# A change to a kernel

A Trainium2 kernel in raw Bass. Each change is traced through the code before it is run; then its result is given, and at the end why.

## The kernel

This version passes the check below. Parts that the changes do not touch are left out, as marked.

~~~python
from contextlib import ExitStack
import concourse.bass as bass
from concourse import mybir
ALU = mybir.AluOpType
ACT = mybir.ActivationFunctionType
AX = mybir.AxisListType
F32 = mybir.dt.float32
BF16 = mybir.dt.bfloat16
F32R = mybir.dt.float32r
I32 = mybir.dt.int32
U32 = mybir.dt.uint32
LN_EPS = 1e-5
# ... lines 13 to 20 left out
def fusion_program(nc, x, txt, ln1_g, ln1_b, w_patch, b_patch, ln2_g, ln2_b, cls_token, pos_emb,
                   w_attn, w_proj, gate_w, w1, b1, w2, b2, out):
    B, C, HH, _ = x.shape
    S, E = txt.shape[1:]
    PS = 16
    G = HH // PS
    T = 1 + G * G + S
# ... lines 28 to 30 left out
    EC = E // 128
    H, DK = 16, E // 16
    X, _, F = w1.shape
    FC = F // 128
    SLOT = 128
# ... lines 36 to 38 left out
    RES = E
    NOBODY = 1 << 20
    RING = 4
# ... lines 42 to 47 stand in the diff
    with ExitStack() as ctx:
        def sb(name, shape, dt=F32):
            return ctx.enter_context(nc.sbuf_tensor(name, shape, dt))
        def sem(name):
            return ctx.enter_context(nc.semaphore(name))
# ... lines 53 to 57 left out
        rows = rows_room[0:T, 0:B * E].rearrange("p (b n) -> p b n", b=B)
        w2_last = rows_room[:, 0:FC * E].rearrange("p (c d) -> p c d", c=FC)
        def carver(room):
            taken = [0]
            def carve(width):
                taken[0] += width
                assert taken[0] <= room.shape[1]
                return room[:, taken[0] - width:taken[0]]
            return carve
        carve = carver(experts[:, 3:X, :].rearrange("p e n -> p (e n)"))
        px = carve(C * PS * HH).rearrange("p (c n) -> p c n", c=C)[0:R]
        pxn = carve(2 * PD).rearrange("p (s n) -> p s n", s=2)[0:R]
        w_patch_sb = carve(PC * E).rearrange("p (c e) -> p c e", c=PC)
# ... lines 71 to 78 stand in the diff
        pxT = carve(2 * PC * R).rearrange("p (s c r) -> p s c r", s=2, c=PC)
        pz = carve(2 * E).rearrange("p (s n) -> p s n", s=2)[0:R]
        b_patch_sb = carve(E)[0:1]
        ones_row = carve(R)[0:1]
        ln2_g_bc = carve(E)[0:R]
        ln2_b_bc = carve(E)[0:R]
        pos_bc = carve(G * E).rearrange("p (w n) -> p w n", w=G)[0:R]
        cls_pos = carve(2 * E).rearrange("p (s n) -> p s n", s=2)[0:1]
# ... lines 87 to 94 stand in the diff
        carve = carver(work[:, :])
        in_slot = carve(B * SLOT // 2).bitcast(BF16).rearrange("p (b s) -> p b s", b=B)[0:T]
        tagged = carve(B * (2 + PIECES) * NBLK // 2).bitcast(BF16)\
            .rearrange("p (b f k) -> p b f k", b=B, f=2 + PIECES)[0:T]
        carve = carver(work[:, :])
# ... lines 100 to 102 left out
        blk_in = carve(RING * 2 * E).rearrange("p (s n) -> p s n", s=RING)
        act_up = sb("act_up", [128, FC, SLOT], F32R)
# ... lines 105 to 114 stand in the diff
        b2_bc = attn_w[:, 0:X * E].rearrange("p (x e) -> p x e", x=X)
        gate_sb = sb("gate_sb", [128, EC, X])
        b1T = sb("b1T", [128, X * FC])
        ident = sb("ident", [128, 128])
        ident_bf = sb("ident_bf", [T, T], BF16)
        mask_bf = sb("mask_bf", [T, HG, T], BF16)
# ... lines 121 to 126 stand in the diff
        px_six = sb("px_six", [R, G, C, 6])
        pz_six = sb("pz_six", [R, G, 6])
# ... lines 129 to 133 left out
        six2 = sb("six2", [T, 2, 6])
        mv1 = sb("mv1", [T, B, 2])
# ... lines 136 to 143 stand in the diff
        lsum = sb("lsum", [T, B])
        lkey = sb("lkey", [T, B, X])
        lfirst = sb("lfirst", [T, B])
        chosen = sb("chosen", [T, B, X])
# ... lines 148 to 175 left out
        bank = [ctx.enter_context(nc.psum_tensor(f"bank{i}", [128, 512], F32)) for i in range(8)]
# ... lines 177 to 187 left out
        st_x2 = [sem("st_x2_0"), sem("st_x2_1")]
        ld_blk = [sem(f"ld_blk{s}") for s in range(RING)]
        ld_b2 = sem("ld_b2")
        st_out = [sem("st_out0"), sem("st_out1")]
# ... lines 192 to 198 stand in the diff
        px_T = sem("px_T")
        px_Tcopied = sem("px_Tcopied")
# ... lines 201 to 203 left out
        pz_normed = sem("pz_normed")
# ... lines 205 to 216 left out
        xn_scaled = sem("xn_scaled")
        xn_ready = sem("xn_ready")
# ... lines 219 to 228 stand in the diff
        max_done = sem("max_done")
        shifted = sem("shifted")
        exp_done = sem("exp_done")
        pT_ps = sem("pT_ps")
        pT_copied = sem("pT_copied")
# ... lines 234 to 241 stand in the diff
        ln2_stats = sem("ln2_stats")
        ln2_pool = sem("ln2_pool")
        ln2_rstd = sem("ln2_rstd")
        x2n_ready = sem("x2n_ready")
        x2T_ps = sem("x2T_ps")
        x2T_copied = sem("x2T_copied")
        logit_ps = sem("logit_ps")
        logit_kept = sem("logit_kept")
# ... lines 250 to 276 left out
        LN1_EARLY, PEELED = 2, 4
        later = -(-(B - 2 * LN1_EARLY) // PEELED)
        LN1_GROUPS = [range(2 * n, 2 * n + 2) for n in range(LN1_EARLY)] + \
            [range(n, min(n + later, B)) for n in range(2 * LN1_EARLY, B, later)]
        PATCH_LOADS = 16 * (3 * (PC // C) + 1)
        def attention_steps(eng, step):
            for s in range(PEELED):
                step(s, s % 2)
# ... lines 285 to 296 stand in the diff
                                     tags[:, :, first:last].unsqueeze(3).to_broadcast(shape), ALU.mult)
        def proj_scale(eng, w):
            z = pz[:, w % 2, :]
            eng.wait_ge(pz_normed, w + 1)
            eng.tensor_tensor(z, z, ln2_g_bc, ALU.mult).then_inc(pz_scaled, 1)
            eng.wait_ge(pz_scaled, w + 1)
# ... lines 303 to 314 stand in the diff
        @block.sync
        def _(sp):
# ... lines 317 to 329 left out
            sp.dma_start(gate_sb[:, :, :], gate_w.rearrange("(k p) x -> p k x", p=128)).then_inc(ld_const, 16)
            sp.dma_start(b1_nat[:, :], b1.rearrange("x (c p) -> (x c) p", p=128)).then_inc(ld_const, 16)
            sp.dma_start(rows[T - S:T, :, :], txt.rearrange("b s e -> s b e")).then_inc(ld_txt, 16)
            sp.wait_ge(cls_done, 1)
            sp.dma_start(rows[0:1, :, :], cls_pos[:, 0:1, :].to_broadcast([1, B, E])).then_inc(ld_txt, 16)
# ... lines 335 to 362 left out
        def _(pool):
# ... lines 364 to 398 left out
            pool.iota(tags[:, :, 1], pattern=[[0, B]], base=0, channel_multiplier=1,
                      allow_small_or_imprecise_dtypes=True).then_inc(pool_const, 1)
            def rstd(mv, rs, chain, base):
                n, m, _ = mv.shape
                pool.tensor_tensor(rs[:, :, 1], mv[:, :, 1], eps[0:n, 0:m], ALU.add).then_inc(chain, 1)
                pool.wait_ge(chain, base + 1)
                pool.tensor_tensor(rs[:, :, 0], rs[:, :, 1], minus_half[0:n, 0:m], ALU.pow).then_inc(chain, 1)
                pool.wait_ge(chain, base + 2)
                return pool.tensor_tensor(rs[:, :, 1], mv[:, :, 0], rs[:, :, 0], ALU.mult)
            def patch_rstd(w):
                pool.wait_ge(px_stats, w + 1)
                rstd(pmv[:, w:w + 1, :], prs[:, w:w + 1, :], px_pool, 2 * w).then_inc(px_rstd, 1)
            patch_rstd(0)
            patch_rstd(1)
            for w in range(G + 2):
                if w >= 2:
                    pool.wait_ge(pz_stats, w - 1)
                    rstd(zmv[:, w - 2:w - 1, :], zrs[:, w - 2:w - 1, :], pz_pool, 2 * (w - 2)).then_inc(pz_rstd, 1)
# ... lines 417 to 424 left out
                if 2 <= w < G + 1:
                    proj_scale(pool, w - 2)
# ... lines 427 to 433 stand in the diff
                rstd(mv1[:, g, :], rs1[:, g, :], ln1_pool, 3 * n).then_inc(ln1_pool, 1)
                pool.wait_ge(ln1_pool, 3 * n + 3)
            def normalise(n, par):
                pool.tensor_tensor(xn[:, par, :], rows[:, n, :],
                                   rs1[:, n, 0:1].to_broadcast([T, E]), ALU.mult).then_inc(xn_scaled, 1)
                pool.wait_ge(xn_scaled, n - 1)
                pool.tensor_tensor(xn[:, par, :], xn[:, par, :],
                                   rs1[:, n, 1:2].to_broadcast([T, E]), ALU.subtract).then_inc(xn_ready, 1)
# ... lines 442 to 460 stand in the diff
                if k >= RING:
                    pool.wait_ge(blk_done, k - RING + 1)
# ... lines 463 to 474 left out
            for par in range(2):
                pool.wait_ge(st_x2[par], 8 * B)
# ... lines 477 to 487 left out
        def _(act):
# ... lines 489 to 498 left out
            act.wait_ge(pool_const, 3)
            act.activation(unused[:, :], eps[0:1, 0:1], ACT.Identity)
            act.wait_ge(ld_patch, PATCH_LOADS)
            def patch_evict(w, par):
# ... lines 503 to 505 left out
                for c in range(PC):
                    src = bank[2 * par + c // 3][:, (c % 3) * R:(c % 3 + 1) * R]
                    ins = act.activation(pxT[:, par, c, :], src, ACT.Identity,
                                         bias=pg[:, 1, c // 2, c % 2:c % 2 + 1],
                                         scale=pg[:, 0, c // 2, c % 2:c % 2 + 1])
                ins.then_inc(px_Tcopied, 1)
            loop_by(2, act, G, patch_evict)
            for n in range(3 * EC + EC):
# ... lines 514 to 516 left out
                act.activation(dst, bank[6][:, 0:EC * 128].rearrange("p (k n) -> p k n", k=EC),
                               ACT.Copy).then_inc(wT_copied, 1)
# ... lines 519 to 586 stand in the diff
                act.activation(lexp[:, part, :], lexp[:, part, :], ACT.Exp).then_inc(l_exp, 1)
            act.activation(unused[:, :], ones_f[0:1, 0:1], ACT.Gelu)
# ... lines 589 to 616 left out
        def _(pe):
# ... lines 618 to 626 left out
            def patch_mm(w, par):
                pe.wait_ge(px_Tcopied, w + 1)
                if not early(w, 2):
                    pe.wait_ge(pz_normed, w - 1)
# ... lines 631 to 653 left out
                ins.then_inc(wT_ps, 1)
            pe.wait_ge(wT_copied, 4 * EC)
# ... lines 656 to 816 stand in the diff
            pe.matmul(bank[4][0:T, last], before[:, :], picks[:, last], start=False, stop=True)
            pe.matmul(bank[5][0:T, last], ones_bf[:, :], picks[:, last], start=False, stop=True).then_inc(rank_ps, 1)
# ... lines 819 to 885 left out
        def _(dve):
            patches = px.rearrange("r c (p w q) -> r c w p q", p=PS, w=G)
            def patch_stats(w):
# ... lines 889 to 894 left out
                dve.bn_aggr(pmv[:, w, :], px_six[:, w, :, :]).then_inc(px_stats, 1)
            def patch_norm(w):
# ... lines 897 to 899 left out
                dve.tensor_scalar(pxn[:, w % 2, :].rearrange("r (c p q) -> r c p q", c=C, p=PS),
                                  patches[:, :, w], prs[:, w, 0:1], prs[:, w, 1:2],
                                  ALU.mult, ALU.subtract).then_inc(px_norm, 1)
            def proj_stats(w):
                dve.wait_ge(pz_ps, w + 1)
                dve.bn_stats(pz_six[:, w, :], bank[4 + w % 2][0:R, 0:E]).then_inc(pz_chain, 1)
                dve.wait_ge(pz_chain, w + 1)
                dve.bn_aggr(zmv[:, w, :], pz_six[:, w, :]).then_inc(pz_stats, 1)
            def proj_norm(w):
                dve.wait_ge(pz_rstd, w + 1)
                if w >= 2:
# ... lines 911 to 916 stand in the diff
                if w < G:
# ... lines 918 to 931 left out
            dve.wait_ge(ld_tok, 16 * G)
            def ln1_statistics(n):
                entries = LN1_GROUPS[n]
                for b in entries:
                    ins = dve.bn_stats(six1[:, b, :], rows[:, b, :])
                ins.then_inc(ln1_chain, 1)
                dve.wait_ge(ln1_chain, n + 1)
                for b in entries:
                    ins = dve.bn_aggr(mv1[:, b, :], six1[:, b, :])
                ins.then_inc(ln1_stats, 1)
# ... lines 942 to 944 left out
            for b in LN1_GROUPS[0]:
                dve.tensor_scalar(xn[:, b, :], rows[:, b, :], rs1[:, b, 0:1], rs1[:, b, 1:2],
                                  ALU.mult, ALU.subtract).then_inc(xn_ready, 1)
            steps = [0]
            def then(*results):
                for ins in results:
# ... lines 951 to 963 stand in the diff
                then(dve.tensor_reduce(lfirst[:, first:last], key, AX.X, ALU.min))
                then(dve.tensor_tensor(pick, key, lfirst[:, first:last].unsqueeze(2).to_broadcast([T, n, X]),
                                       ALU.is_equal))
                if first:
# ... lines 968 to 1028 stand in the diff
                    subtract_largest(1)
# ... lines 1030 to 1054 stand in the diff
            dve.wait_ge(rank_ps, 1)
# ... lines 1056 to 1146 left out
            first = {}
# ... lines 1148 to 1164 left out
            last = {}
# ... lines 1166 to 1176 left out
def kernel(**inputs):
# ... lines 1178 to 1190 left out
    shape = (images, tokens, inputs["txt"].shape[2])
# ... lines 1192 to 1195 left out
~~~

## The check

Each version is built for the chip and then run in the instruction-level simulator with its race detector on. The run must end, and the outputs must be finite and agree with the reference within bounds. A version can fail by a data race, a semaphore race, a deadlock, NaN or inf, wrong values, a read of memory that it has not written, or a refusal by the build. The simulator fills memory that was never written with NaN and refuses most reads of bytes that still belong to an earlier tile. The race detector takes semaphore waits and drains, with what follows from them, as order. Queue order serves between TensorE's matmuls and transposes, except in the row-tile case below; on another engine it does not order a compute instruction's write after an earlier compute instruction's read, whatever the distance. It also counts as data races, when nothing orders them, two engines on one PSUM bank and 32-partition quadrant, reads included; two matmuls from different row tiles of one tiling mode into one bank and quadrant; and two Pool instructions in which different Q7 cores both read or both write the same 16 partitions, the cores being counted from each operand's start partition. A wait on an engine's compute instruction covers its earlier compute instructions. Most reads of SBUF or PSUM bytes last written under another tensor's name are refused, padding included.

## Change 1, to the kernel above

~~~diff
--- before.py
+++ after.py
@@ -42,6 +42,7 @@
     PIECES = 3
     HG = 4
     NG = H // HG
+    PAIRS = 4
     token_rows = nc.dram_tensor("token_rows", [B * T, 2 * E], F32)
     patch_rows = nc.dram_tensor("patch_rows", [G, R, E], F32)
     out_rows = out.rearrange("b t d -> (b t) d")
@@ -71,8 +72,8 @@
         w_nat = carve(4 * EC * E).rearrange("p (n e) -> p n e", n=4 * EC)
         b1_nat = carve(128)[0:X * FC]
         carve = carver(w1_ring[:, :, :].rearrange("p s n -> p (s n)"))
-        probs = carve(2 * H * T).rearrange("p (s h t) -> p s h t", s=2, h=H)[0:T]
-        probsT = carve(H * T).rearrange("p (h t) -> p h t", h=H)[0:T]
+        probs = carve(H * T).rearrange("p (j i t) -> p j i t", j=PAIRS, i=HG)[0:T]
+        probsT = carve(H * T).rearrange("p (j c v t) -> p j c v t", j=PAIRS, c=EC, v=2)[0:T]
         WORK = 5120
         work = sb("work", [128, WORK])
         carve = carver(work[:, :])
@@ -87,8 +88,10 @@
         carve = carver(work[:, :])
         xn = carve(2 * E).rearrange("p (s n) -> p s n", s=2)[0:T]
         xnT = carve(2 * EC * T).rearrange("p (s k t) -> p s k t", s=2, k=EC)
-        v_aug = carve(2 * H * (DK + 1)).rearrange("p (s h d) -> p s h d", s=2, h=H)[0:T]
-        o_sb = carve(E)[0:T]
+        v_pad = carve(2 * H * 2 * DK).rearrange("p (s g u d) -> p s g u d", s=2, g=H // 2, u=4)[0:T]
+        q_sb = carve(EC * T).rearrange("p (c t) -> p c t", c=EC)
+        k_pair = carve(2 * EC * T).rearrange("p (c v t) -> p c v t", c=EC, v=2)
+        rsum = carve(EC * T)
         oT = carve(EC * T).rearrange("p (k t) -> p k t", k=EC)
         x2 = carve(4 * E).rearrange("p (s n) -> p s n", s=2)[0:T]
         x2T = carve(EC * T).rearrange("p (k t) -> p k t", k=EC)
@@ -105,10 +108,6 @@
         act_low = sb("act_low", [128, FC, SLOT], F32R)
         w2_up = sb("w2_up", [128, FC, E], F32R)
         w2_low = sb("w2_low", [128, FC, E], F32R)
-        qk_up, qk_low = [v[:, :, :].rearrange("p c t -> p (c t)")[:, 0:2 * EC * T]
-                         .rearrange("p (n k t) -> p n k t", n=2, k=EC) for v in (act_up, act_low)]
-        heads_up, heads_low = [v[:, :, :].rearrange("p c e -> p (c e)")[:, 0:H * T]
-                               .rearrange("p (k h t) -> p k h t", k=EC, h=H // EC) for v in (w2_up, w2_low)]
         attn_w = sb("attn_w", [128, EC * 3 * E + EC * E])
         w_attnT = attn_w[:, 0:EC * 3 * E].rearrange("p (k n) -> p k n", k=EC)
         w_projT = attn_w[:, EC * 3 * E:].rearrange("p (k n) -> p k n", k=EC)
@@ -121,6 +120,8 @@
         before = sb("before", [T, T], BF16)
         ones_bf = sb("ones_bf", [T, T], BF16)
         head_of = sb("head_of", [128, H // EC])
+        in_pair = sb("in_pair", [128, 2])
+        ones_pair = sb("ones_pair", [T, 2, 2 * DK])
         minus_half = sb("minus_half", [128, B])
         eps = sb("eps", [128, B])
         pg = sb("pg", [128, 2, C, PC // C])
@@ -136,8 +137,7 @@
         rs1 = sb("rs1", [T, B, 2])
         mv2 = sb("mv2", [T, 2, 2])
         rs2 = sb("rs2", [T, 2, 2])
-        smax = sb("smax", [T, 2, H])
-        rsum = sb("rsum", [T, H])
+        smax = sb("smax", [T, PAIRS, HG])
         logits = sb("logits", [T, B, X])
         lmax = sb("lmax", [T, B])
         lexp = sb("lexp", [T, B, X])
@@ -192,7 +192,9 @@
         pool_const = sem("pool_const")
         pool_chain = sem("pool_chain")
         cls_done = sem("cls_done")
+        v_zero = sem("v_zero")
         v_ones = sem("v_ones")
+        pairs_known = sem("pairs_known")
         px_stats = sem("px_stats")
         px_rstd = sem("px_rstd")
         px_norm = sem("px_norm")
@@ -219,10 +221,8 @@
         xnT_ps = sem("xnT_ps")
         xnT_copied = sem("xnT_copied")
         qk_ps = sem("qk_ps")
-        qk_upper = sem("qk_upper")
-        qk_split = sem("qk_split")
-        heads_upper = sem("heads_upper")
-        heads_lower = sem("heads_lower")
+        q_copied = sem("q_copied")
+        k_copied = sem("k_copied")
         v_ps = sem("v_ps")
         v_copied = sem("v_copied")
         scores_ps = sem("scores_ps")
@@ -234,8 +234,6 @@
         pv_ps = sem("pv_ps")
         rsum_done = sem("rsum_done")
         o_done = sem("o_done")
-        oT_ps = sem("oT_ps")
-        oT_copied = sem("oT_copied")
         proj_ps = sem("proj_ps")
         resid_done = sem("resid_done")
         ln2_chain = sem("ln2_chain")
@@ -285,12 +283,8 @@
             with eng.Fori(2, B // 2 - 1) as i:
                 step(2 * i, 0)
                 step(2 * i + 1, 1)
-            for s in range(B - 2, B + 3):
+            for s in range(B - 2, B + 2):
                 step(s, s % 2)
-        def side_by_side(eng, heads, qk, c):
-            shape = [128, H // EC, T]
-            return eng.tensor_tensor(heads[:, c, :, :], qk[:, 1, c, :].bitcast(F32).unsqueeze(1).to_broadcast(shape),
-                                     head_of[:, :].unsqueeze(2).to_broadcast(shape), ALU.mult)
         def tag(eng, first, last):
             shape = [T, B, last - first, NBLK]
             return eng.tensor_tensor(tagged[:, :, first:last, :], in_blk[:, :, :].unsqueeze(2).to_broadcast(shape),
@@ -303,12 +297,6 @@
             eng.tensor_tensor(z, z, pos_bc[:, w, :], ALU.add).then_inc(pz_done, 1)
         def entry(n):
             return n if not isinstance(n, int) or 0 <= n < B else None
-        def probsT_bank(b, g):
-            return bank[2 + g] if closing(b) else bank[6 + g % 2]
-        def logit_bank(r):
-            return bank[7] if closing(r) else bank[1]
-        def closing(b):
-            return isinstance(b, int) and b >= B - 2
         def early(index, least):
             return isinstance(index, int) and index < least
         block = ctx.enter_context(nc.Block())
@@ -427,7 +415,12 @@
             for par in range(2):
                 pool.wait_ge(st_patch[par], 8 * G)
             pool.wait_ge(ld_txt, 32)
-            pool.memset(v_aug[:, :, :, :], 1.0).then_inc(v_ones, 1)
+            pool.memset(v_pad[:, :, :, :, :], 0.0).then_inc(v_zero, 1)
+            pool.memset(ones_pair[:, :, :], 0.0).then_inc(v_zero, 1)
+            pool.wait_ge(v_zero, 2)
+            for v in range(2):
+                ins = pool.memset(ones_pair[:, v, v * DK:(v + 1) * DK], 1.0)
+            ins.then_inc(v_ones, 1)
             def ln1_rstd(n):
                 g = slice(LN1_GROUPS[n].start, LN1_GROUPS[n].stop)
                 pool.wait_ge(ln1_stats, n + 1)
@@ -442,19 +435,15 @@
             for n in range(LN1_EARLY):
                 ln1_rstd(n)
             def attention(s, par):
-                ahead, f, r = entry(s + 2), entry(s), entry(s - 3)
-                if r is not None:
-                    pool.wait_ge(ln2_stats, r + 1)
-                    rstd(mv2[:, 1 - par:2 - par, :], rs2[:, 1 - par:2 - par, :], ln2_pool, 2 * r).then_inc(ln2_rstd, 1)
-                if f is not None:
-                    pool.wait_ge(qk_split, f + 1)
-                    for c in range(EC):
-                        side_by_side(pool, heads_low, qk_low, c).then_inc(heads_lower, 1)
+                ahead, b = entry(s + 2), entry(s - 1)
                 if ahead is not None:
                     pool.wait_ge(xnT_ps, s + 1)
                     normalise(ahead, par)
                 if isinstance(s, int) and s + LN1_EARLY < len(LN1_GROUPS):
                     ln1_rstd(s + LN1_EARLY)
+                if b is not None:
+                    pool.wait_ge(ln2_stats, b + 1)
+                    rstd(mv2[:, 1 - par:2 - par, :], rs2[:, 1 - par:2 - par, :], ln2_pool, 2 * b).then_inc(ln2_rstd, 1)
             attention_steps(pool, attention)
             last_row = pool.to_reg(B * T - 1)
             def load_block(k):
@@ -519,68 +508,77 @@
             act.wait_ge(wT_ps, 4 * EC + 1)
             act.activation(b1T[:, :], bank[6][:, 0:X * FC], ACT.Copy).then_inc(wT_copied, 1)
             act.wait_ge(v_ones, 1)
+            act.wait_ge(pairs_known, 1)
+            A, V, OX = bank[0], bank[1], bank[7]
             def copy_xnT(n, par):
                 act.wait_ge(xnT_ps, n + 1)
                 if not early(n, 2):
                     act.wait_ge(v_ps, n - 1)
-                act.activation(xnT[:, par, :, :], bank[7][:, 0:EC * T].rearrange("p (k t) -> p k t", k=EC),
+                act.activation(xnT[:, par, :, :], OX[:, 0:EC * T].rearrange("p (k t) -> p k t", k=EC),
                                ACT.Copy).then_inc(xnT_copied, 1)
+            def copy_q(n):
+                act.wait_ge(qk_ps, n + 1)
+                if not early(n, 1):
+                    act.wait_ge(scores_ps, NG * n)
+                act.activation(q_sb, A[:, 0:EC * T].rearrange("p (c t) -> p c t", c=EC), ACT.Copy)\
+                   .then_inc(q_copied, 1)
+            def copy_k(n, v):
+                act.activation(k_pair[:, :, v, :], A[:, EC * T:2 * EC * T].rearrange("p (c t) -> p c t", c=EC),
+                               ACT.Identity, scale=in_pair[:, v:v + 1]).then_inc(k_copied, 1)
+            def copy_v(n, par):
+                act.wait_ge(v_ps, n + 1)
+                if not early(n, 2):
+                    act.wait_ge(pv_ps, n - 1)
+                act.activation(v_pad[:, par, :, 0:4:3, :],
+                               V[0:T, 0:E].rearrange("p (g v d) -> p g v d", g=H // 2, v=2), ACT.Copy)\
+                   .then_inc(v_copied, 1)
             copy_xnT(0, 0)
+            copy_q(0)
+            copy_k(0, 0)
+            copy_k(0, 1)
+            copy_v(0, 0)
+            copy_xnT(1, 1)
             def attention(s, par):
-                n, f, e, b, r = entry(s + 1), entry(s), entry(s - 1), entry(s - 2), entry(s - 3)
-                A, BB = bank[0], bank[1]
+                f, n, m, r = entry(s), entry(s + 1), entry(s + 2), entry(s - 2)
                 def copy_pT(g):
-                    act.wait_ge(pT_ps, NG * b + g + 1)
-                    if g == 0 and not early(b, 1):
-                        act.wait_ge(pv_ps, b)
-                    act.activation(probsT[:, HG * g:HG * (g + 1), :],
-                                   probsT_bank(b, g)[0:T, 0:HG * T].rearrange("p (h t) -> p h t", h=HG),
+                    act.wait_ge(pT_ps, NG * f + g + 1)
+                    if g == 0 and not early(f, 1):
+                        act.wait_ge(pv_ps, f)
+                    act.activation(probsT[:, g, :, :, :],
+                                   bank[2 + g][0:T, 0:HG * T].rearrange("p (c v t) -> p c v t", c=EC, v=2),
                                    ACT.Copy).then_inc(pT_copied, 1)
                 def exponentiate(g):
-                    act.wait_ge(shifted, NG * e + g + 1)
-                    p = probs[:, 1 - par, HG * g:HG * (g + 1), :]
-                    act.activation(p, p, ACT.Exp, scale=float(DK) ** -0.5).then_inc(exp_done, 1)
-                if b is not None:
-                    copy_pT(0)
-                    copy_pT(1)
-                if f is not None:
-                    act.wait_ge(qk_ps, f + 1)
-                    if not early(f, 1):
-                        act.wait_ge(scores_ps, NG * f)
-                    act.activation(qk_up, A[:, 0:2 * EC * T].rearrange("p (n k t) -> p n k t", n=2, k=EC),
-                                   ACT.Copy).then_inc(qk_upper, 1)
-                if b is not None:
-                    copy_pT(2)
-                    copy_pT(3)
-                ending = isinstance(e, int) and e == B - 1
-                if e is not None:
-                    for g in range(NG if ending else 2):
-                        exponentiate(g)
-                if n is not None:
-                    copy_xnT(n, 1 - par)
-                if f is not None:
-                    act.wait_ge(v_ps, f + 1)
-                    if not early(f, 2):
-                        act.wait_ge(pv_ps, f - 1)
-                    act.activation(v_aug[:, par, :, 0:DK],
-                                   BB[0:T, 0:E].rearrange("p (h d) -> p h d", h=H), ACT.Copy)\
-                       .then_inc(v_copied, 1)
+                    act.wait_ge(shifted, NG * f + g + 1)
+                    act.activation(probs[:, g, :, :], probs[:, g, :, :], ACT.Exp, scale=float(DK) ** -0.5)\
+                       .then_inc(exp_done, 1)
                 if r is not None:
                     act.wait_ge(x2T_ps, r + 1)
                     if not early(r, 1):
                         act.wait_ge(logit_ps, r)
                     act.activation(x2T[:, :, :], A[:, 0:EC * T].rearrange("p (k t) -> p k t", k=EC),
                                    ACT.Copy).then_inc(x2T_copied, 1)
-                if e is not None and not ending:
+                if f is not None:
+                    exponentiate(0)
+                if n is not None:
+                    copy_v(n, 1 - par)
+                if f is not None:
+                    exponentiate(1)
+                    copy_pT(0)
                     exponentiate(2)
-                if b is not None:
-                    act.wait_ge(oT_ps, b + 1)
-                    if not early(b, 1):
-                        act.wait_ge(proj_ps, b)
-                    act.activation(oT[:, :, :], BB[:, 0:EC * T].rearrange("p (k t) -> p k t", k=EC),
-                                   ACT.Copy).then_inc(oT_copied, 1)
-                if e is not None and not ending:
+                    copy_pT(1)
+                if n is not None:
+                    copy_q(n)
+                if f is not None:
                     exponentiate(3)
+                    copy_pT(2)
+                if n is not None:
+                    copy_k(n, 0)
+                if f is not None:
+                    copy_pT(3)
+                if m is not None:
+                    copy_xnT(m, par)
+                if n is not None:
+                    copy_k(n, 1)
             attention_steps(act, attention)
             for n, part in enumerate((slice(0, B - 1), slice(B - 1, B))):
                 act.wait_ge(l_shifted, n + 1)
@@ -656,161 +654,136 @@
             pe.wait_ge(ld_const, 32)
             pe.transpose(bank[6][:, 0:X * FC], b1_nat[:, :], ident[0:X * FC, 0:X * FC]).then_inc(wT_ps, 1)
             pe.wait_ge(wT_copied, 4 * EC + 1)
+            A, V, O, OX = bank[0], bank[1], bank[6], bank[7]
             def norm_T(n, par):
                 pe.wait_ge(xn_ready, n + 1)
                 for k in range(EC):
-                    ins = pe.transpose(bank[7][:, k * T:(k + 1) * T], xn[:, par, k * 128:(k + 1) * 128],
+                    ins = pe.transpose(OX[:, k * T:(k + 1) * T], xn[:, par, k * 128:(k + 1) * 128],
                                        ident[0:T, 0:T])
                 ins.then_inc(xnT_ps, 1)
-            norm_T(0, 0)
-            pe.wait_ge(px_Tcopied, G)
-            pe.wait_ge(pz_normed, G)
+            def project_qk(n, par):
+                pe.wait_ge(xnT_copied, n + 1)
+                for m in range(2 * EC):
+                    for k in range(EC):
+                        ins = pe.matmul(A[:, m * T:(m + 1) * T], w_attnT[:, k, m * 128:(m + 1) * 128],
+                                        xnT[:, par, k, :], start=(k == 0), stop=(k == EC - 1))
+                ins.then_inc(qk_ps, 1)
+            def project_v(n, par):
+                for k in range(EC):
+                    ins = pe.matmul(V[0:T, 0:E], xnT[:, par, k, :], w_attnT[:, k, 2 * E:3 * E],
+                                    start=(k == 0), stop=(k == EC - 1))
+                ins.then_inc(v_ps, 1)
+            def mask(g):
+                pe.matmul(bank[2 + g][0:T, 0:HG * T], ident_bf[:, :],
+                          mask_bf[:, :, :].rearrange("p h t -> p (h t)"), start=True, stop=False)
             picks = chosen_bf[:, :, :].rearrange("p b x -> p (b x)")
             def early_ranks():
                 pe.wait_ge(chosen_done, 1)
+                pe.wait_ge(pT_copied, NG * B)
                 pe.matmul(bank[4][0:T, 0:B * X], before[:, :], picks, start=True, stop=False)
                 for d in range(1, B):
                     pe.matmul(bank[4][0:T, d * X:B * X], ones_bf[:, :], picks[:, 0:(B - d) * X],
                               start=False, stop=False)
                 pe.matmul(bank[5][0:T, 0:B * X], ones_bf[:, :], picks, start=True, stop=False)\
                   .then_inc(early_ranks_ps, 1)
+            norm_T(0, 0)
+            pe.wait_ge(px_Tcopied, G)
+            pe.wait_ge(pz_normed, G)
+            project_qk(0, 0)
+            project_v(0, 0)
+            norm_T(1, 1)
+            for g in range(NG):
+                mask(g)
+            pe.wait_ge(v_ones, 1)
             def attention(s, par):
-                n, f, b, r = entry(s + 1), entry(s), entry(s - 2), entry(s - 3)
-                A, BB = bank[0], bank[1]
-                def probs_T(g, b=b, par=par):
-                    pe.wait_ge(exp_done, NG * b + g + 1)
-                    if closing(b):
-                        pe.wait_ge(shifted, NG * (B - 1) + g + 1)
-                    elif g >= 2:
-                        pe.wait_ge(pT_copied, NG * b + g - 1)
-                    elif g == 1 and f is not None:
-                        pe.wait_ge(xnT_copied, f + 1)
-                    elif g == 0 and not early(b, 1):
-                        pe.wait_ge(o_done, b)
-                    for j in range(HG):
-                        ins = pe.transpose(probsT_bank(b, g)[0:T, j * T:(j + 1) * T],
-                                           probs[:, par, HG * g + j, :], ident[0:T, 0:T])
+                f, n, m, b, r = entry(s), entry(s + 1), entry(s + 2), entry(s - 1), entry(s - 2)
+                def probs_T(g):
+                    pe.wait_ge(exp_done, NG * f + g + 1)
+                    for i in range(HG):
+                        ins = pe.transpose(bank[2 + g][0:T, i * T:(i + 1) * T], probs[:, g, i, :], ident[0:T, 0:T])
                     ins.then_inc(pT_ps, 1)
-                def weighted_v(g):
-                    if closing(b):
-                        pe.wait_ge(pT_copied, NG * b + g + 1)
-                    for h in range(HG * g, HG * (g + 1)):
-                        ins = pe.matmul(bank[6][0:T, h * (DK + 1):(h + 1) * (DK + 1)], probsT[:, h, :],
-                                        v_aug[:, par, h, :], start=True, stop=True)
-                    if g == NG - 1:
-                        ins.then_inc(pv_ps, 1)
-                def mask(g):
-                    if not early(f, 1):
-                        pe.wait_ge(shifted, NG * (f - 1) + g + 1)
-                    pe.matmul(bank[2 + g][0:T, 0:HG * T], ident_bf[:, :],
-                              mask_bf[:, :, :].rearrange("p h t -> p (h t)"), start=True, stop=False)
-                def scores(g):
-                    c, h = HG * g // (H // EC), HG * g % (H // EC)
-                    pe.wait_ge(heads_lower, EC * f + c + 1)
-                    out = bank[2 + g][0:T, 0:HG * T]
-                    for n, (q, k) in enumerate(((qk_up, heads_up), (qk_low, heads_up), (qk_up, heads_low))):
-                        ins = pe.matmul(out, q[:, 0, c, :], k[:, c, h:h + HG, :].rearrange("p h t -> p (h t)"),
-                                        start=False, stop=(n == 2))
-                    ins.then_inc(scores_ps, 1)
-                fills = isinstance(s, int) and s == B
-                filled_before = isinstance(s, int) and s == B + 1
-                if b is not None and not filled_before:
-                    probs_T(0)
-                    probs_T(1)
-                if f is not None:
-                    pe.wait_ge(xnT_copied, f + 1)
-                    if not early(f, 4):
-                        pe.wait_ge(x2T_copied, f - 3)
-                    elif f >= 1:
-                        pe.wait_ge(qk_split, f)
-                    for m in range(2 * EC):
-                        for k in range(EC):
-                            ins = pe.matmul(A[:, m * T:(m + 1) * T], w_attnT[:, k, m * 128:(m + 1) * 128],
-                                            xnT[:, par, k, :], start=(k == 0), stop=(k == EC - 1))
-                    ins.then_inc(qk_ps, 1)
-                if b is not None and not filled_before:
-                    probs_T(2)
-                    probs_T(3)
-                if f is not None:
-                    if not early(f, 3):
-                        pe.wait_ge(resid_done, f - 2)
-                    elif f >= 1:
-                        pe.wait_ge(v_copied, f)
-                    if not early(f, 4):
-                        pe.wait_ge(logit_kept, f - 3)
+                def next_mask(g):
+                    pe.wait_ge(pT_copied, NG * f + g + 1)
+                    mask(g)
+                if r is not None:
+                    if f is not None:
+                        pe.wait_ge(k_copied, 2 * f + 2)
+                    pe.wait_ge(x2n_ready, r + 1)
                     for k in range(EC):
-                        ins = pe.matmul(BB[0:T, 0:E], xnT[:, par, k, :], w_attnT[:, k, 2 * E:3 * E],
-                                        start=(k == 0), stop=(k == EC - 1))
-                    ins.then_inc(v_ps, 1)
-                    mask(0)
-                    mask(1)
-                if b is not None:
-                    if not closing(b):
-                        pe.wait_ge(pT_copied, NG * (b + 1))
-                    pe.wait_ge(v_copied, b + 1)
-                    weighted_v(0)
-                if f is not None:
-                    mask(2)
-                    mask(3)
-                if b is not None:
-                    weighted_v(1)
-                if n is not None:
-                    norm_T(n, 1 - par)
-                if b is not None:
-                    weighted_v(2)
-                if f is not None:
-                    pe.wait_ge(heads_upper, f + 1)
-                    scores(0)
-                if b is not None:
-                    weighted_v(3)
-                if f is not None:
-                    scores(1)
-                if r is not None:
-                    pe.wait_ge(x2n_ready, r + 1)
-                    if f is None:
-                        pe.wait_ge(x2T_copied, r)
-                    for k in range(EC):
-                        ins = pe.transpose(A[:, k * T:(k + 1) * T], x2[:, 1 - par, k * 128:(k + 1) * 128],
+                        ins = pe.transpose(A[:, k * T:(k + 1) * T], x2[:, par, k * 128:(k + 1) * 128],
                                            ident[0:T, 0:T])
                     ins.then_inc(x2T_ps, 1)
                 if f is not None:
-                    scores(2)
-                if fills:
-                    probs_T(0, b + 1, 1 - par)
-                    probs_T(1, b + 1, 1 - par)
+                    pe.wait_ge(q_copied, f + 1)
+                    pe.wait_ge(k_copied, 2 * f + 2)
+                    for c in range(EC):
+                        for j in range(PAIRS):
+                            rows_j = slice(32 * j, 32 * j + 32)
+                            ins = pe.matmul(bank[2 + j][0:T, c * 2 * T:(c + 1) * 2 * T], q_sb[rows_j, c, :],
+                                            k_pair[rows_j, c, :, :].rearrange("p v t -> p (v t)"),
+                                            start=False, stop=(c == EC - 1))
+                            if c == EC - 1:
+                                ins.then_inc(scores_ps, 1)
+                if r is not None:
+                    pe.wait_ge(x2T_copied, r + 1)
+                    pe.wait_ge(xnT_copied, s + 2 if n is not None else B)
+                    for k in range(EC):
+                        ins = pe.matmul(OX[0:T, E:E + X], x2T[:, k, :], gate_sb[:, k, :],
+                                        start=(k == 0), stop=(k == EC - 1))
+                    ins.then_inc(logit_ps, 1)
+                if n is not None:
+                    project_qk(n, 1 - par)
+                    if r is not None:
+                        pe.wait_ge(resid_done, r + 1)
+                    if f is not None:
+                        pe.wait_ge(v_copied, f + 1)
+                    project_v(n, 1 - par)
+                if f is not None:
+                    probs_T(0)
                 if b is not None:
                     pe.wait_ge(o_done, b + 1)
-                    if f is not None:
-                        pe.wait_ge(v_copied, f + 1)
-                    else:
-                        pe.wait_ge(resid_done, b)
-                        pe.wait_ge(logit_kept, b - 1)
+                    if n is not None:
+                        pe.wait_ge(v_copied, n + 1)
+                    elif r is not None:
+                        pe.wait_ge(resid_done, r + 1)
                     for k in range(EC):
-                        ins = pe.transpose(BB[:, k * T:(k + 1) * T], o_sb[:, k * 128:(k + 1) * 128],
-                                           ident[0:T, 0:T])
-                    ins.then_inc(oT_ps, 1)
-                if f is not None:
-                    scores(3)
-                if fills:
-                    probs_T(2, b + 1, 1 - par)
-                    probs_T(3, b + 1, 1 - par)
-                if b is not None:
-                    pe.wait_ge(oT_copied, b + 1)
-                if r is not None:
-                    pe.wait_ge(x2T_copied, r + 1)
-                    if b is None:
-                        pe.wait_ge(logit_kept, r)
-                    for k in range(EC):
-                        ins = pe.matmul(logit_bank(r)[0:T, E:E + X], x2T[:, k, :], gate_sb[:, k, :],
-                                        start=(k == 0), stop=(k == EC - 1))
-                    ins.then_inc(logit_ps, 1)
-                if b is not None:
-                    for k in range(EC):
-                        ins = pe.matmul(BB[0:T, 0:E], oT[:, k, :], w_projT[:, k, :],
+                        ins = pe.matmul(V[0:T, E:2 * E], oT[:, k, :], w_projT[:, k, :],
                                         start=(k == 0), stop=(k == EC - 1))
                     ins.then_inc(proj_ps, 1)
-                    if isinstance(b, int) and b == B - 1:
-                        early_ranks()
+                if f is not None:
+                    probs_T(1)
+                if m is not None:
+                    if r is not None:
+                        pe.wait_ge(logit_kept, r + 1)
+                    pe.wait_ge(xnT_copied, s + 2)
+                    norm_T(m, par)
+                if f is not None:
+                    probs_T(2)
+                    probs_T(3)
+                    if n is not None:
+                        for g in range(NG - 1):
+                            next_mask(g)
+                    pe.wait_ge(pT_copied, NG * (f + 1))
+                    if b is not None:
+                        pe.wait_ge(o_done, b + 1)
+                    pe.wait_ge(v_copied, f + 1)
+                    for c in range(EC):
+                        for v in range(2):
+                            for j in range(PAIRS):
+                                out = O[32 * j:32 * j + 32, c * T:(c + 1) * T]
+                                pe.matmul(out, v_pad[:, par, PAIRS * c + j, 2 * v:2 * v + 2, :]
+                                          .rearrange("p u d -> p (u d)"), probsT[:, j, c, v, :],
+                                          start=(c == 0 and v == 0), stop=(v == 1), skip_group_check=True)
+                    for v in range(2):
+                        for j in range(PAIRS):
+                            out = O[32 * j:32 * j + 32, EC * T:2 * EC * T]
+                            ins = pe.matmul(out, ones_pair[:, v, :], probsT[:, j, :, v, :],
+                                            start=False, stop=(v == 1), skip_group_check=True)
+                    ins.then_inc(pv_ps, 1)
+                    if n is not None:
+                        next_mask(NG - 1)
+                if b is not None and f is None:
+                    early_ranks()
             attention_steps(pe, attention)
             pe.wait_ge(chosen_done, 2)
             last = slice((B - 1) * X, B * X)
@@ -911,6 +884,9 @@
                     dve.wait_ge(st_patch[w % 2], 16 * (w // 2))
                 dve.tensor_scalar(pz[:, w % 2, :], bank[4 + w % 2][0:R, 0:E], zrs[:, w, 0:1], zrs[:, w, 1:2],
                                   ALU.mult, ALU.subtract).then_inc(pz_normed, 1)
+            dve.wait_ge(pool_const, 8)
+            dve.tensor_reduce(in_pair[:, :], head_of[:, :].rearrange("p (j v) -> p v j", v=2), AX.X, ALU.add)\
+               .then_inc(pairs_known, 1)
             patch_stats(0)
             patch_stats(1)
             for w in range(G + 2):
@@ -951,13 +927,16 @@
                     ins.then_inc(r_chain, 1)
                 steps[0] += len(results)
                 dve.wait_ge(r_chain, steps[0])
-            def choose(first, last):
+            def shift_logits(first, last):
                 n = last - first
                 over_x = lmax[:, first:last].unsqueeze(2).to_broadcast([T, n, X])
-                lg, key, pick = logits[:, first:last, :], lkey[:, first:last, :], chosen[:, first:last, :]
+                lg, key = logits[:, first:last, :], lkey[:, first:last, :]
                 then(dve.tensor_reduce(lmax[:, first:last], lg, AX.X, ALU.max))
                 dve.tensor_tensor(lexp[:, first:last, :], lg, over_x, ALU.subtract).then_inc(l_shifted, 1)
                 then(dve.tensor_tensor(key, lg, over_x, ALU.is_equal))
+            def choose(first, last):
+                n = last - first
+                key, pick = lkey[:, first:last, :], chosen[:, first:last, :]
                 then(dve.scalar_tensor_tensor(out=key, in0=key, scalar=float(-X),
                                               in1=expert_no[:, :].unsqueeze(1).to_broadcast([T, n, X]),
                                               op0=ALU.mult, op1=ALU.add))
@@ -968,61 +947,40 @@
                     dve.wait_ge(early_ranks_ps, 1)
                 dve.tensor_copy(chosen_bf[:, first:last, :], pick).then_inc(chosen_done, 1)
             dve.wait_ge(pool_const, 14)
+            A, V, O, OX = bank[0], bank[1], bank[6], bank[7]
             def attention(s, par):
-                f, b, r = entry(s), entry(s - 2), entry(s - 3)
-                A, BB = bank[0], bank[1]
-                if f is not None:
-                    dve.wait_ge(qk_upper, f + 1)
-                    if not early(f, 1):
-                        dve.wait_ge(scores_ps, NG * f)
-                    dve.tensor_tensor(qk_low, A[:, 0:2 * EC * T].rearrange("p (n k t) -> p n k t", n=2, k=EC),
-                                      qk_up.bitcast(F32), ALU.subtract).then_inc(qk_split, 1)
-                    for c in range(EC):
-                        ins = side_by_side(dve, heads_up, qk_up, c)
-                    ins.then_inc(heads_upper, 1)
-                if r is not None:
-                    dve.wait_ge(ln2_rstd, r + 1)
-                    if not early(r, 2):
-                        dve.wait_ge(x2T_ps, r - 1)
-                    dve.tensor_scalar(x2[:, 1 - par, 0:E], x2[:, 1 - par, RES:RES + E], rs2[:, 1 - par, 0:1],
-                                      rs2[:, 1 - par, 1:2], ALU.mult, ALU.subtract).then_inc(x2n_ready, 1)
-                early_choice = isinstance(r, int) and r == B - 2
+                f, b, r = entry(s), entry(s - 1), entry(s - 2)
+                ending = isinstance(s, int) and s == B
                 def keep_logits():
                     dve.wait_ge(logit_ps, r + 1)
-                    dve.tensor_copy(logits[:, r, :], logit_bank(r)[0:T, E:E + X]).then_inc(logit_kept, 1)
+                    dve.tensor_copy(logits[:, r, :], OX[0:T, E:E + X]).then_inc(logit_kept, 1)
                 def largest(g):
                     dve.wait_ge(scores_ps, NG * f + g + 1)
-                    dve.tensor_reduce(smax[:, par, HG * g:HG * (g + 1)],
-                                      bank[2 + g][0:T, 0:HG * T].rearrange("p (h t) -> p h t", h=HG),
+                    dve.tensor_reduce(smax[:, g, :], bank[2 + g][0:T, 0:HG * T].rearrange("p (h t) -> p h t", h=HG),
                                       AX.X, ALU.max).then_inc(max_done, 1)
                 def subtract_largest(g):
-                    heads = slice(HG * g, HG * (g + 1))
                     dve.wait_ge(max_done, NG * f + g + 1)
-                    if g == 0 and not early(f, 2):
-                        dve.wait_ge(pT_ps, NG * (f - 1))
-                    dve.tensor_tensor(probs[:, par, heads, :],
+                    if g == 0 and not early(f, 1):
+                        dve.wait_ge(pT_ps, NG * f)
+                    dve.tensor_tensor(probs[:, g, :, :],
                                       bank[2 + g][0:T, 0:HG * T].rearrange("p (h t) -> p h t", h=HG),
-                                      smax[:, par, heads].unsqueeze(2).to_broadcast([T, HG, T]),
+                                      smax[:, g, :].unsqueeze(2).to_broadcast([T, HG, T]),
                                       ALU.subtract).then_inc(shifted, 1)
-                if isinstance(s, int) and s + LN1_EARLY < len(LN1_GROUPS):
-                    ln1_statistics(s + LN1_EARLY)
+                if b is not None:
+                    dve.wait_ge(pv_ps, b + 1)
+                    dve.reciprocal(rsum, O[:, EC * T:2 * EC * T]).then_inc(rsum_done, 1)
+                    dve.wait_ge(rsum_done, b + 1)
+                    if not early(b, 1):
+                        dve.wait_ge(proj_ps, b)
+                    dve.tensor_tensor(oT.rearrange("p k t -> p (k t)"), O[:, 0:EC * T], rsum, ALU.mult)\
+                       .then_inc(o_done, 1)
+                if r is not None:
+                    keep_logits()
+                if ending:
+                    dve.wait_ge(logit_kept, B - 1)
+                    shift_logits(0, B - 1)
                 if f is not None:
                     largest(0)
-                if b is not None:
-                    ov = bank[6][0:T, 0:H * (DK + 1)].rearrange("p (h d) -> p h d", h=H)
-                    dve.wait_ge(pv_ps, b + 1)
-                    dve.reciprocal(rsum[:, :], ov[:, :, DK]).then_inc(rsum_done, 1)
-                    dve.wait_ge(rsum_done, b + 1)
-                    if not early(b, 1):
-                        dve.wait_ge(oT_ps, b)
-                    dve.tensor_tensor(o_sb.rearrange("p (h d) -> p h d", h=H), ov[:, :, 0:DK],
-                                      rsum[:, :].unsqueeze(2).to_broadcast([T, H, DK]), ALU.mult)\
-                       .then_inc(o_done, 1)
-                if early_choice:
-                    keep_logits()
-                    dve.wait_ge(logit_kept, B - 1)
-                    choose(0, B - 1)
-                if f is not None:
                     largest(1)
                     subtract_largest(0)
                     largest(2)
@@ -1030,25 +988,33 @@
                     largest(3)
                     subtract_largest(2)
                     subtract_largest(3)
+                if isinstance(s, int) and s + LN1_EARLY < len(LN1_GROUPS):
+                    ln1_statistics(s + LN1_EARLY)
                 if b is not None:
-                    res = x2[:, par, RES:RES + E]
+                    res = x2[:, 1 - par, RES:RES + E]
                     dve.wait_ge(proj_ps, b + 1)
                     if not early(b, 2):
-                        dve.wait_ge(st_x2[par], 8 * (b - par))
-                    dve.tensor_tensor(res, BB[0:T, 0:E], rows[:, b, :], ALU.add).then_inc(resid_done, 1)
+                        dve.wait_ge(st_x2[1 - par], 8 * (b - (1 - par)))
+                    dve.tensor_tensor(res, V[0:T, E:2 * E], rows[:, b, :], ALU.add).then_inc(resid_done, 1)
                     dve.wait_ge(resid_done, b + 1)
-                    dve.bn_stats(six2[:, par, :], res).then_inc(ln2_chain, 1)
+                    dve.bn_stats(six2[:, 1 - par, :], res).then_inc(ln2_chain, 1)
                     dve.wait_ge(ln2_chain, b + 1)
-                if r is not None and not early_choice:
-                    keep_logits()
+                    dve.bn_aggr(mv2[:, 1 - par, :], six2[:, 1 - par, :]).then_inc(ln2_stats, 1)
+                if ending:
+                    choose(0, B - 1)
                 if b is not None:
-                    dve.bn_aggr(mv2[:, par, :], six2[:, par, :]).then_inc(ln2_stats, 1)
+                    dve.wait_ge(ln2_rstd, b + 1)
+                    if not early(b, 2):
+                        dve.wait_ge(x2T_ps, b - 1)
+                    dve.tensor_scalar(x2[:, 1 - par, 0:E], x2[:, 1 - par, RES:RES + E], rs2[:, 1 - par, 0:1],
+                                      rs2[:, 1 - par, 1:2], ALU.mult, ALU.subtract).then_inc(x2n_ready, 1)
             attention_steps(dve, attention)
             def weight_piece(n):
                 return dve.tensor_copy(tags[:, :, 2 + n], weight[:, :])
             def rest_of_weight(n):
                 return dve.tensor_tensor(weight[:, :], weight[:, :], tags[:, :, 2 + n], ALU.subtract)
             dve.wait_ge(logit_kept, B)
+            shift_logits(B - 1, B)
             choose(B - 1, B)
             dve.wait_ge(l_exp, 2)
             then(dve.tensor_reduce(lsum[:, :], lexp[:, :, :], AX.X, ALU.add))
~~~

### Trace

1. Hunks in diff order.
   - PAIRS=4.
   - probs becomes [T,4,HG,T], single-buffered; probsT becomes [T,4,EC,2,T] (both in w1_ring).
   - work is recarved: v_pad, q_sb, k_pair and rsum come in, o_sb goes.
   - The head buffers over act_up/w2_up go; in_pair and ones_pair come.
   - smax loses its parity; v_zero, pairs_known, q_copied and k_copied replace qk_upper, qk_split, heads_*, oT_ps and oT_copied.
   - Steps end at B+1 instead of B+2.
   - Pool: zeros and ones, later normalise/rstd. ACT: copies of q, k, v, probsT, x2T, xnT. PE: row-tiled scores into banks 2..5, column-tiled PV into bank 6, proj in bank 1 columns E:2E, logits in bank 7 columns E:E+X. DVE: in_pair, oT, shift_logits/choose.

2. Shapes. H=16 and DK=E//16. probsT needs 4*EC*2=16, so EC=2, E=256, DK=16. Head h = 8c+2j+v sits at partition 32j+16v of chunk c. `head_of` rearranged "(j v) -> v j" and summed gives in_pair[p,v] for v=(p//16)%2, which is right if head_of is the head indicator, as its old use shows. New work use is 512+4T+1024+2T+4T+2T+2T+1024+2T = 2560+16T. 2T must fit in 256 columns (bank 7), so T<=128 and the use is at most 4608 of 5120. It fits.

3. Scores. K=32 operands `q_sb[rows_j, c, :]` and `k_pair[rows_j, c]` start at 0/32/64/96, legal by the Trainium skill (TensorE). k_pair zeroes the other head of each pair, so output column (c,v,t) holds head (c,j,v). Do different row tiles meet in one bank? Tile j writes only bank[2+j], for c=0 and c=1 alike. The mask matmul there has K=T, another tiling mode if T>32. The value of T is left out, and the printed lines do not fix G or S. Accumulation: mask start=True covers 4T columns, and both c matmuls use start=False, so they add. The c=0 half never gets a stop=True of its own; early_ranks already leaves columns of bank 4 without a stop of their own before DVE reads them, and on hardware last_mm has no effect per the Trainium skill (PSUM).

4. Can `scores_ps` counts be met by the wrong tile? The increments come from j=0..3 in issue order. The Trainium skill (TensorE) says matmuls complete in program order even when tiles overlap, so NG*f+g+1 names tile g. A checker that drops that order across row tiles would object; this is a residual risk.

5. PV. v_pad u=0 and u=3 are filled through `0:4:3`, u=1,2 stay zero. Slice 2v:2v+2 gives [V0,0] or [0,V1], 32 columns, output partitions 32j..32j+31. Flags: (c=0,v=0) start=True clears only quadrant j of bank 6; (0,1) adds; (1,0) finds clear bits and overwrites; (1,1) adds. The sums with ones_pair use start=False: v=0 overwrites, v=1 adds. All 128 partitions and 4T columns are written before `dve.reciprocal(rsum, O[:, EC * T:2 * EC * T])`. The rhs `probsT[:, j, :, v, :]` is [T,EC,T] against an output [32,EC*T]: equal counts, legal strides, though acceptance of the unequal ranks is not shown.

6. First writers. The Pool zeroes v_pad and ones_pair, waits `v_zero, 2`, writes the ones, then v_ones. ACT waits v_ones before copy_v, PE before step 0. The prologue masks come after `xnT_copied, 1`, which ACT posts after v_ones, so the Pool's earlier constants are ordered. in_pair: `pairs_known` is awaited by ACT. DVE's `pool_const, 8` must cover head_of; the lines writing head_of are left out.

7. Bank 0. Step s: x2T transposes wait k_copied 2f+2, so q and k copies of f are over. project_qk(n) follows x2T_copied r+1. At s=0, k_copied 2 precedes project_qk(1). At s=B, the k wait is absent, but step B-1 already waited 2B. Closed.

8. Bank 1. project_v(n) waits `resid_done, r+1` (the proj of s-2, the latest one) and `v_copied, f+1`. proj(b) waits v_copied n+1; at s=B-1, v_copied B was awaited at s=B-2 and resid_done r+1=B-2 is awaited now. At s=B resid_done is B-1. ACT and DVE reads never overlap, since proj_ps follows the V copy and the next v_ps follows resid_done.

9. Bank 7. Logits wait xnT_copied s+2; norm_T(m) waits logit_kept r+1. For s>=B-2 m is None: does logits(r) at s=B-1 race with keep_logits(B-4)? x2n_ready r+1 is posted at the end of DVE step s-1, after that step's keep_logits. Ordered.

10. Banks 2..5. probs_T(g) waits exp_done, which follows shifted, hence both DVE reads. next_mask(g) waits pT_copied 4f+g+1. early_ranks at s=B (b=B-1, f None) waits pT_copied 4B. In the prologue, px_Tcopied G and pz_normed G clear the banks.

11. Bank 6: PV waits `o_done, b+1` before start=True. oT is rewritten only after proj_ps >= b. rsum's rewrite is ordered by pv_ps, itself behind o_done.

12. Buffers. xnT[par] rewrite for m waits v_ps m-1=s+1. q_sb waits scores_ps 4n, and both k copies follow it on ACT. v_pad waits pv_ps n-1; probsT waits pv_ps f; probs waits pT_ps 4f. smax has one slot: largest(g) of f+1 follows scores of f+1, issued after PE waited exp_done of f, so after the subtract. x2[1-par] matches b's parity and waits x2T_ps b-1 and st_x2 8*(b-(1-par)).

13. Deadlock, middle step s. PE: x2T(r), scores, logits, qk(n), v(n), pT0, proj(b), pT1, norm_T(m), pT2, pT3, masks 0 to 2, PV, mask 3. ACT: x2T, exp0, V(n), exp1, pT0, exp2, pT1, q, exp3, pT2, k0, pT3, xnT(m), k1. proj needs V(n) and o_done, both earlier; pT3 needs exp3, behind q only, whose qk_ps is issued. DVE posts logit_kept before largest, and stalls on proj_ps only after all four shifts. The Pool normalises s+2 before it waits ln2_stats. First trip: n=1 uses the prologue's copy_xnT(1,1). LN1: step 0 normalises image 2 from group 1, computed early; step 2 uses group 2 from step 0.

14. Tail. s=B: DVE keeps B-2, shifts, does resid after proj_ps B, chooses, and PE's early_ranks waits chosen_done 1. PE issued proj first, so no cycle. s=B+1 handles r=B-1 on all engines; b is None. Then shift_logits posts l_shifted 2 and choose waits early_ranks_ps. The loads over w1_ring and attn_w are in left-out lines.

15. Weighing: no printed line yields a fault. The riskiest new access is the four row-tiled score streams with counted increments, closed by one bank per tile and in-order matmul completion. Remaining doubts are head_of's count, T against 32 and the rank of the ones_pair matmul. The forecast is a pass.

Verdict before the run: it passes the check (chance of passing: 75 in 100).

### Result

The version failed with a semaphore race.

~~~text
SemaphoreRace: PE (I-1951) waits for semaphore $161 xn_ready >= 2, which can be met by DVE (I-3458) (incremented it to 2) and also by Pool (I-628) (incremented it to 3): on hardware the wait may pass after either.
~~~

## Trying a fix

PE (I-1951) is `norm_T(1, 1)`, which waits `xn_ready` >= 2 so that image 1 is in `xn[:, 1, :]`. DVE normalises images 0 and 1 and brings the count to 1 and 2. Pool (I-628) brings it to 3 in `normalise(2, 0)`, at step 0. Of other engines' work that call waits only for `xnT_ps` >= 1, posted by `norm_T(0, 0)`, which needs DVE's first increment alone. So Pool's increment is ordered neither after DVE's second one nor after PE's wait, and the two can swap. Before the change Pool waited `qk_split` 1 first, posted by DVE after both images; the change removed that. The repair can put Pool's first increment after DVE's second. A single wait on `xn_ready` >= 2 before Pool's `attention_steps` does so; every later Pool increment follows it, and no other new semaphore at the printed lines has two engines posting it.

~~~diff
--- before.py
+++ after.py
@@ -435,4 +435,5 @@
             for n in range(LN1_EARLY):
                 ln1_rstd(n)
+            pool.wait_ge(xn_ready, 2)
             def attention(s, par):
                 ahead, b = entry(s + 2), entry(s - 1)
~~~

Pool's increment to 3 now follows both increments that PE's wait counts. Pool waits after posting both early `ln1_rstd` groups, on which DVE's two normalisations likely depend, so no cycle should arise; only DVE can meet the new wait, as Pool has not yet posted. No count or space changes. The main risk is a second fault hidden by this one, in the row-tiled scores, the `ones_pair` matmul or left-out lines. Chance of passing: 77 in 100.

The patched version passed the check.

The run confirms that the added wait removes the report and that the check finds no second fault; the patched version was not run on a chip. The patch cures the fault. It gives up only the overlap of Pool's first `normalise` with DVE's work on image 1, which the passing kernel did not have either. The forecast's "likely" on DVE's two normalisations guessed at left-out lines; the run ended without a deadlock.

## Why change 1 failed

The rule that decides the case: where all increments are by 1, as here, a wait for at least a count that its engine does not already know reached is sound only if an increment it does not count is ordered after the wait, or after the increments that it counts. It is the race detector's rule, and it holds for a chip. Pool's increment could bring the count to 2 while `xn[:, 1, :]` is unfinished, and PE would transpose unfinished data. In the passing kernel `pool.wait_ge(qk_split, f + 1)` protected these lines.

The trace in hindsight. No step counted `xn_ready`. Step 13 came closest: its "LN1" sentence followed `normalise` for image 2 only to ask whether its statistics were ready, not which engine's increment could satisfy PE's wait. Step 1 listed the replacement of `qk_split` by name but did not record that Pool's wait on it went as well, and no later step asked what else that wait had ordered. Step 4 examined counted increments from a single engine and left out the semaphore with two. The printed code sufficed, so step 15's "no printed line yields a fault" was false.

Step 13 also says that DVE stalls on `proj_ps` only after all four shifts. For b>=1 it waits `dve.wait_ge(proj_ps, b)` before `oT`, ahead of them. That is harmless, because this projection was issued one PE step earlier. The same step puts exp3 "behind q only", but on ACT it also follows the copies of pT0 and pT1. PE issues both of those transposes before pT3, so this is harmless too. Step 14 says that s=B+1 handles r=B-1 on all engines, but Pool has no work there: its `attention` acts only on `ahead`, `b` and the LN1 groups. That slip is harmless as well.

To carry over. When a change deletes a wait, list every semaphore that several engines increment. For each wait on such a semaphore, check that every increment it does not count is still ordered after the wait, or after the increments that it counts.
